# Two-part cross-attention with output projection, bias and residual

A Trainium2 kernel in Tile, and a series of changes to it. Each change is traced through the code, then its result is given.

The main loop runs over `m`, which names one of four 1024-token blocks `j` and one of five head groups `c`; iteration `m` computes step `m`'s scores and softmax and applies step `m - 1`'s probabilities to the values. TensorE does the projections, scores, value products and output projection, ScalarE copies all but the last of these out of PSUM and takes the exponential, VectorE does maxima, sums, reciprocals, 32×32 transposes and the final bias and residual add, and GpSimd subtracts the maxima and multiplies by the reciprocals. The eight PSUM banks are split into `LOW` and `HIGH`, the probabilities rotate through three `wide` buffers and one `narrow` one, and token blocks alternate between the two `xs` buffers. Key and value weights pass through five slots laid over `aTs[1]`, and `wo` later takes the place of the context `cT`. The framework records every read and write of a tile in code order and places the semaphore waits from that record.

## The reference

~~~python
import numpy as np
import jax
import jax.numpy as jnp
def _softmax(x, axis=-1):
    return jax.nn.softmax(x, axis=axis)
def _gelu(x):
    return jax.nn.gelu(x, approximate=True)
def _silu(x):
    return jax.nn.silu(x)
def _sigmoid(x):
    return jax.nn.sigmoid(x)
def _layernorm(x, axis=-1, eps=1e-05):
    m = jnp.mean(x, axis=axis, keepdims=True)
    v = jnp.var(x, axis=axis, keepdims=True)
    return (x - m) / jnp.sqrt(v + eps)
def _scatter_add(tgt, idx, src, axis=0):
    return tgt.at[idx].add(src)
def _segment_sum(src, seg, n):
    return jax.ops.segment_sum(src, seg, n)
kernel_name = 'mk_xattn_seq_d1_seqx_r2_e184a8'
def setup_inputs(seed: int=0):
    np.random.seed(seed)
    _w = jnp.asarray
    def _rec_inputs():
        import jax
        import jax.numpy as jnp
        _rk = jax.random.key(seed)
        x = -0.0001108 + 0.9999 * jax.random.normal(jax.random.fold_in(_rk, 1), (2, 2048, 640), jnp.float32)
        _lenS = 2048 - jax.random.randint(jax.random.fold_in(_rk, 7), (2,), 0, max(1, 2048 // 4) + 1, jnp.int32)
        _lenS2 = 154 - jax.random.randint(jax.random.fold_in(_rk, 8), (2,), 0, max(1, 154 // 4) + 1, jnp.int32)
        _ctx_2048P = jax.random.normal(jax.random.fold_in(_rk, 11), (2, 16, 1024), jnp.float32)
        _ctx_2048c = jax.random.dirichlet(jax.random.fold_in(_rk, 511), 0.3 * jnp.ones((16,), jnp.float32), (2, 154))
        _ctx_2048t = jnp.einsum('bsk,bkd->bsd', _ctx_2048c, _ctx_2048P)
        _ctx_2048t = _ctx_2048t * jax.lax.rsqrt(jnp.mean(jnp.square(_ctx_2048t)) + 1e-12) * 0.953939
        ctx_2048 = -0.000395056 + 1.00006 * (_ctx_2048t + 0.3 * jax.random.normal(jax.random.fold_in(_rk, 611), (2, 154, 1024), jnp.float32))
        return (x, ctx_2048)
    x, ctx_2048 = _rec_inputs()
    def _L0_xattn_setup():
        import jax, jax.numpy as jnp
        import numpy as np
        NUM_HEADS = 20
        TEXT_LEN = 77
        IP_SCALE = 1.0
        def _attend(q, k, v, sm_scale):
            scores = jnp.einsum('bhsd,bhld->bhsl', q, k) * sm_scale
            probs = jax.nn.softmax(scores, axis=-1)
            return jnp.einsum('bhsl,bhld->bhsd', probs, v)
        def _split_heads(x, h):
            b, s, c = x.shape
            return x.reshape(b, s, h, c // h).transpose(0, 2, 1, 3)
        def _merge_heads(x):
            b, h, s, d = x.shape
            return x.transpose(0, 2, 1, 3).reshape(b, s, h * d)
        key = jax.random.key(seed)
        ks = jax.random.split(key, 8)
        B, S, C, CC, L = (8, 2048, 640, 1024, TEXT_LEN + 4)
        sd_q = 1.0 / np.sqrt(C)
        sd_kv = 1.0 / np.sqrt(CC)
        return {'hidden_states': jax.random.normal(ks[0], (B, S, C), jnp.float32), 'encoder_hidden_states': jax.random.normal(ks[1], (B, L, CC), jnp.float32), 'Wq': jax.random.normal(ks[2], (C, C), jnp.float32) * sd_q, 'Wk': jax.random.normal(ks[3], (C, CC), jnp.float32) * sd_kv, 'Wv': jax.random.normal(ks[4], (C, CC), jnp.float32) * sd_kv, 'Wk_ip': jax.random.normal(ks[5], (C, CC), jnp.float32) * sd_kv, 'Wv_ip': jax.random.normal(ks[6], (C, CC), jnp.float32) * sd_kv, 'Wo': jax.random.normal(ks[7], (C, C), jnp.float32) * sd_q, 'bo': jnp.zeros((C,), jnp.float32)}
    _L0_xattn_all = _L0_xattn_setup()
    _L0_xattn_in = {k: v for k, v in _L0_xattn_all.items() if k in ('Wq', 'Wk', 'Wv', 'Wk_ip', 'Wv_ip', 'Wo', 'bo')}
    del _L0_xattn_all
    return {'x': x, 'ctx_2048': ctx_2048, 'L0_xattn_Wq': _L0_xattn_in['Wq'], 'L0_xattn_Wk': _L0_xattn_in['Wk'], 'L0_xattn_Wv': _L0_xattn_in['Wv'], 'L0_xattn_Wk_ip': _L0_xattn_in['Wk_ip'], 'L0_xattn_Wv_ip': _L0_xattn_in['Wv_ip'], 'L0_xattn_Wo': _L0_xattn_in['Wo'], 'L0_xattn_bo': _L0_xattn_in['bo']}
def reference(x, ctx_2048, L0_xattn_Wq, L0_xattn_Wk, L0_xattn_Wv, L0_xattn_Wk_ip, L0_xattn_Wv_ip, L0_xattn_Wo, L0_xattn_bo):
    import jax
    import jax.numpy as jnp
    def _L0_xattn_ref(hidden_states, encoder_hidden_states, Wq, Wk, Wv, Wk_ip, Wv_ip, Wo, bo):
        import jax, jax.numpy as jnp
        import numpy as np
        NUM_HEADS = 20
        TEXT_LEN = 77
        IP_SCALE = 1.0
        def _attend(q, k, v, sm_scale):
            scores = jnp.einsum('bhsd,bhld->bhsl', q, k) * sm_scale
            probs = jax.nn.softmax(scores, axis=-1)
            return jnp.einsum('bhsl,bhld->bhsd', probs, v)
        def _split_heads(x, h):
            b, s, c = x.shape
            return x.reshape(b, s, h, c // h).transpose(0, 2, 1, 3)
        def _merge_heads(x):
            b, h, s, d = x.shape
            return x.transpose(0, 2, 1, 3).reshape(b, s, h * d)
        residual = hidden_states
        B, S, C = hidden_states.shape
        H = NUM_HEADS
        D = C // H
        sm_scale = 1.0 / jnp.sqrt(jnp.asarray(D, hidden_states.dtype))
        text = encoder_hidden_states[:, :TEXT_LEN, :]
        ip = encoder_hidden_states[:, TEXT_LEN:, :]
        q = _split_heads(hidden_states @ Wq.T, H)
        k = _split_heads(text @ Wk.T, H)
        v = _split_heads(text @ Wv.T, H)
        out_text = _merge_heads(_attend(q, k, v, sm_scale))
        k_ip = _split_heads(ip @ Wk_ip.T, H)
        v_ip = _split_heads(ip @ Wv_ip.T, H)
        out_ip = _merge_heads(_attend(q, k_ip, v_ip, sm_scale))
        out = out_text + IP_SCALE * out_ip
        out = out @ Wo.T + bo
        return out + residual
    x = _L0_xattn_ref(x, ctx_2048, L0_xattn_Wq, L0_xattn_Wk, L0_xattn_Wv, L0_xattn_Wk_ip, L0_xattn_Wv_ip, L0_xattn_Wo, L0_xattn_bo)
    return x
_drawn_inputs = setup_inputs
def setup_inputs(seed=0):
    import zlib
    import numpy as np
    out = dict(_drawn_inputs(seed))
    spreads = {'L0_xattn_bo': (0.0, 0.1)}
    factors = {}
    for name, (base, spread) in spreads.items():
        noise = np.random.default_rng([zlib.crc32(name.encode()), seed]).standard_normal(out[name].shape)
        drawn = base * np.exp(spread * noise) if base else spread * noise
        out[name] = jnp.asarray(drawn.astype(out[name].dtype))
    for name, factor in factors.items():
        out[name] = (out[name] * factor).astype(out[name].dtype)
    return out
~~~

## The kernel

This version passes the check below.

~~~python
from contextlib import ExitStack
import concourse.bass as bass
import concourse.tile as tile
from concourse import mybir
from concourse.bass import ds, ts
from concourse._compat import with_exitstack
F32 = mybir.dt.float32
AF = mybir.ActivationFunctionType
ALU = mybir.AluOpType
AX = mybir.AxisListType
B, S, C, CC, LT = 2, 2048, 640, 1024, 154
H, D, TEXT = 20, 32, 77
IP = LT - TEXT
@with_exitstack
def kernel_body(
    ctx: ExitStack,
    tc: tile.TileContext,
    xT: bass.AP,
    ctxT: bass.AP,
    WqT: bass.AP,
    WkT: bass.AP,
    WkipT: bass.AP,
    WvT: bass.AP,
    WvipT: bass.AP,
    WoT: bass.AP,
    bo: bass.AP,
    outT: bass.AP,
):
    nc = tc.nc
    P = 128
    NC = C // P
    NCC = CC // P
    G = P // D
    TB = 512
    NH = 2
    BLK = NH * TB
    NT = BLK // P
    NBLK = B * S // BLK
    GROUPS = ((0, 3), (3, 3), (6, 2))
    L = TEXT
    assert TEXT == IP
    NK = (2 * L + D - 1) // D
    LP = NK * D
    SCALE = 1.0 / float(D) ** 0.5
    NM = NBLK * NC
    NV = NBLK * NH * NC
    OPEN = 4
    LEAD = (2, 1)
    FETCH = 3
    const = ctx.enter_context(tc.tile_pool(name="const", bufs=1))
    qpool = ctx.enter_context(tc.tile_pool(name="qpool", bufs=5))
    small = ctx.enter_context(tc.tile_pool(name="small", bufs=4))
    opool = ctx.enter_context(tc.tile_pool(name="opool", bufs=2))
    rpool = ctx.enter_context(tc.tile_pool(name="rpool", bufs=4))
    psum = ctx.enter_context(tc.tile_pool(name="psum", bufs=1, space=bass.MemoryType.PSUM))
    banks = [psum.tile([P, TB], F32, name=f"bank_{n}") for n in range(2 * G)]
    LOW, HIGH = banks[:G], banks[G:]
    turn = []
    def turn_to(half, n=G):
        turn[:] = half[:1] if n == 1 else (half[: min(n, G) - 1] + half[-1:]) * 2
    def bank():
        return turn.pop(0)
    wq = const.tile([P, NC, C], F32, name="wq")
    bo_sb = const.tile([P, NC], F32, name="bo_sb")
    kT = const.tile([P, NC, B, 2, L], F32, name="kT")
    v4 = const.tile([P, NC, G, NK, D], F32, name="v4")
    xs = [const.tile([P, NC, BLK], F32, name=f"x_{n}") for n in range(2)]
    aTs = [const.tile([P, NC, BLK], F32, name=f"aT_{n}") for n in range(2)]
    tT = const.tile([P, NT, G, NK, D], F32, name="tT")
    wide = [const.tile([P, 3, G, LP], F32, name=f"pb3_{n}") for n in range(3)]
    narrow = const.tile([P, 2, G, LP], F32, name="pb2")
    for t in wide + [narrow]:
        nc.gpsimd.memset(t[:, :, :, 2 * L :], 0.0)
    vTs = [const.tile([P, B, LP], F32, name=f"vT_{n}") for n in range(2)]
    vS = const.tile([P, NC, B, LP], F32, name="vS")
    for t in vTs:
        nc.gpsimd.memset(t[:, :, 2 * L :], 0.0)
    wo_ct = const.tile([P, NC * C], F32, name="wo_ct")
    wo = wo_ct.rearrange("p (k o) -> p k o", k=NC)
    cT = wo_ct[:, : NCC * B * LT].rearrange("p (k b t l) -> p k b t l", k=NCC, b=B, t=2)
    wslots = [aTs[1][:, n, :].rearrange("p (k o) -> p k o", k=NCC) for n in range(NC)]
    ctx.enter_context(tc.manual_schedule())
    def block_of(m):
        j, c = divmod(m, NC)
        return j, c, j * BLK // S
    wlist = [
        (src, c) for c in range(NC) for src in (WkT, WkipT, WvT, WvipT)
    ]
    loaded = []
    def load_w():
        n = len(loaded)
        if n < len(wlist):
            src, c = wlist[n]
            w = wslots[n % len(wslots)]
            nc.sync.dma_start(
                out=w, in_=src[:, ts(c, P)].rearrange("(k p) o -> p k o", p=P)
            )
            loaded.append(w)
    def project_kv(n, t):
        out = bank()[:, : B * L].rearrange("p (b l) -> p b l", b=B)
        for k in range(NCC):
            nc.tensor.matmul(
                out, loaded[n][:, k, :], cT[:, k, :, t, :], start=(k == 0), stop=(k == NCC - 1)
            )
        return out
    def project_k(c, t):
        nc.scalar.copy(kT[:, c, :, t, :], project_kv(4 * c + t, t))
        load_w()
    def project_v(c, t):
        nc.scalar.copy(vTs[c % 2][:, :, ds(t * L, L)], project_kv(4 * c + 2 + t, t))
    def square_v(c):
        nc.vector.transpose(
            vS[:, c].rearrange("p b l -> p (b l)"),
            vTs[c % 2].rearrange("p b l -> p (b l)"),
        )
    def spread_v(c, b):
        for g in range(G):
            for r in range(G):
                nc.sync.dma_start(
                    out=v4[r * D : (r + 1) * D, c, g].rearrange("p k d -> p (k d)"),
                    in_=vS[g * D : (g + 1) * D, c, b],
                )
            if b == 0 and g < 2:
                load_w()
    slices = []
    def load_x():
        if slices:
            j, h, k = slices.pop(0)
            nc.scalar.dma_start(
                out=xs[j % 2][:, k, ts(h, TB)], in_=xT[ts(k, P), ds(j * BLK + h * TB, TB)]
            )
    qTs = {}
    def queries(m, h):
        if m >= NM:
            return
        j, c, _ = block_of(m)
        pq = bank()
        for k in range(NC):
            nc.tensor.matmul(
                pq,
                wq[:, k, ts(c, P)],
                xs[j % 2][:, k, ts(h, TB)],
                start=(k == 0),
                stop=(k == NC - 1),
            )
        qT = qpool.tile([P, TB], F32, tag="qT", name=f"qT_{m}_{h}")
        nc.scalar.copy(qT, pq)
        qTs[(m, h)] = qT
    def pb_of(m, s):
        return narrow if s == 2 else wide[(2 * m + s) % 3]
    def keys_of(m, s):
        return pb_of(m, s)[:, :, :, : 2 * L]
    def rows_of(m, s):
        return keys_of(m, s).rearrange("p n g (t l) -> p (n g) t l", l=L)
    def scores(m, s, ps):
        _, c, b = block_of(m)
        first, n = GROUPS[s]
        for t in range(n):
            h, st = divmod(first + t, TB // P)
            for g in range(G):
                nc.tensor.matmul(
                    ps[g][:, ts(t, 2 * L)],
                    qTs[(m, h)][g * D : (g + 1) * D, ts(st, P)],
                    kT[g * D : (g + 1) * D, c, b].rearrange("p t l -> p (t l)"),
                    start=True,
                    stop=True,
                )
    def take(m, s, ps):
        n = GROUPS[s][1]
        for g in range(G):
            nc.scalar.copy(
                keys_of(m, s)[:, :, g], ps[g][:, : n * 2 * L].rearrange("p (n l) -> p n l", n=n)
            )
    def maxima(m, s):
        n = GROUPS[s][1] * G
        mx = small.tile([P, n, 2], F32, tag=f"mx{n}", name=f"mx_{m}_{s}")
        nc.vector.tensor_reduce(mx, rows_of(m, s), AX.X, ALU.max)
        nc.gpsimd.tensor_tensor(
            rows_of(m, s), rows_of(m, s), mx.unsqueeze(3).to_broadcast([P, n, 2, L]), ALU.subtract
        )
    def exponential(m, s):
        e = keys_of(m, s).rearrange("p n g l -> p (n g) l")
        nc.scalar.activation(e, e, AF.Exp, scale=SCALE)
    rdens = {}
    def sums(m, s):
        n = GROUPS[s][1] * G
        den = small.tile([P, n, 2], F32, tag=f"den{n}", name=f"den_{m}_{s}")
        nc.vector.tensor_reduce(den, rows_of(m, s), AX.X, ALU.add)
        rden = small.tile([P, n, 2], F32, tag=f"rden{n}", name=f"rden_{m}_{s}")
        nc.vector.reciprocal(rden, den)
        rdens[s] = rden
    def normalise(m, s):
        n = GROUPS[s][1] * G
        nc.gpsimd.tensor_tensor(
            rows_of(m, s), rows_of(m, s), rdens[s].unsqueeze(3).to_broadcast([P, n, 2, L]), ALU.mult
        )
    def soften(m, s):
        exponential(m, s)
        sums(m, s)
        normalise(m, s)
    def transpose(m, s):
        first, n = GROUPS[s]
        nc.vector.transpose(
            tT[:, first : first + n].rearrange("p n g k s -> p (n g k s)"),
            pb_of(m, s).rearrange("p n g l -> p (n g l)"),
        )
    def attend(m, pa):
        c = block_of(m)[1]
        for k in range(NK):
            for r in range(G):
                rows = slice(r * D, (r + 1) * D)
                for g in range(G):
                    nc.tensor.matmul(
                        pa[r][g * D : (g + 1) * D, : NT * D],
                        v4[rows, c, g, k, :],
                        tT[rows, :, g, k, :],
                        start=(k == 0),
                        stop=(k == NK - 1),
                    )
    def take_attention(m, pa):
        j, c, _ = block_of(m)
        rows = aTs[j % 2][:, c, :].rearrange("p (n r s) -> p r n s", n=NT, r=G)
        for r in range(G):
            nc.scalar.copy(rows[:, r], pa[r][:, : NT * D].rearrange("p (n s) -> p n s", n=NT))
    class Out:
        def __init__(self, v):
            self.v = v
            self.j, r = divmod(v, NH * NC)
            self.h, self.o = divmod(r, NC)
            self.tok = ds(self.j * BLK + self.h * TB, TB)
            self.res = self.po = None
            self.k = 0
        def fetch(self):
            if self.res is None:
                self.res = rpool.tile([P, TB], F32, tag="res", name=f"res_{self.v}")
                nc.sync.dma_start(out=self.res, in_=xT[ts(self.o, P), self.tok])
        def step(self):
            if self.po is None:
                self.po = bank()
            nc.tensor.matmul(
                self.po,
                wo[:, self.k, ts(self.o, P)],
                aTs[self.j % 2][:, self.k, ts(self.h, TB)],
                start=(self.k == 0),
                stop=(self.k == NC - 1),
            )
            self.k += 1
        def store(self):
            ot = opool.tile([P, TB], F32, tag="ot", name=f"ot_{self.v}")
            nc.vector.scalar_tensor_tensor(
                ot, self.po, bo_sb[:, self.o : self.o + 1], self.res, ALU.add, ALU.add
            )
            nc.sync.dma_start(out=outT[ts(self.o, P), self.tok], in_=ot)
    outs = [Out(v) for v in range(NV)]
    opened, finished = [], []
    attended = [0] * NBLK
    def fill(n, most=OPEN):
        while n > 0:
            o = next((o for o in opened if o.k < attended[o.j]), None)
            if o is None:
                v = len(finished) + len(opened)
                if v == NV or len(opened) == most or attended[outs[v].j] == 0:
                    return
                outs[v].fetch()
                opened.append(outs[v])
                continue
            o.step()
            n -= 1
            if o.k == NC:
                opened.remove(o)
                finished.append(o)
    stored = []
    def flush():
        for o in finished[len(stored) :]:
            o.store()
            stored.append(o)
            for o in outs[len(stored) : len(stored) + FETCH]:
                o.fetch()
    def load_wq(lo, hi):
        nc.sync.dma_start(
            out=wq[:, :, lo * P : hi * P],
            in_=WqT[:, lo * P : hi * P].rearrange("(k p) o -> p k o", p=P),
        )
    for k in range(NC):
        nc.scalar.dma_start(out=wq[:, k, :P], in_=WqT[ts(k, P), :P])
    for h in range(NH):
        for k in range(NC):
            nc.sync.dma_start(out=xs[0][:, k, ts(h, TB)], in_=xT[ts(k, P), ts(h, TB)])
    load_wq(1, 2)
    half = NCC // 2
    for k in (0, half):
        nc.sync.dma_start(
            out=wo_ct[:, ds(k * B * LT, half * B * LT)].rearrange("p (k n) -> p k n", k=half),
            in_=ctxT[ds(k * P, half * P), :].rearrange("(k p) n -> p k n", p=P),
        )
        load_w()
    load_wq(2, 3)
    load_w()
    load_w()
    load_w()
    load_wq(3, NC)
    nc.sync.dma_start(out=bo_sb, in_=bo.rearrange("(c p) -> p c", p=P))
    warm = tT[:, 0].rearrange("p g k s -> p (g k s)")[:, :P]
    nc.vector.memset(warm, 0.0)
    for _ in range(7):
        nc.tensor.matmul(LOW[0][:, :P], warm, warm, start=True, stop=True)
    turn_to(HIGH)
    for m, h in ((0, 0), (0, 1), (1, 0)):
        queries(m, h)
    turn_to(HIGH, NH)
    for t in range(2):
        project_k(0, t)
    def plan(m):
        q = [lambda h=h: queries(m + LEAD[h], h) for h in range(NH)]
        out = lambda: fill(NC)
        if m < NC:
            v = [lambda t=t: project_v(m, t) for t in range(2)]
            k = [lambda t=t: project_k(m + 1, t) for t in range(2) if m + 1 < NC]
            return q[:1] + v, k + q[1:]
        if m == NM - 1:
            return [out], [out] + [lambda: fill(NC - 1)] * OPEN
        if m == NM - 2:
            return [out], [out, q[1]]
        if m % NC == 0:
            return q, [out] * 2
        return [out, q[0]], [out, q[1]]
    def is_late(m):
        return m == NC or (m > NC and m % NC == 1)
    for m in range(NM + 1):
        j, c, _ = block_of(m)
        new = m < NM
        old = m >= 1
        after1, after2 = plan(m) if new else ([], [])
        flush()
        if new:
            for g, half in ((0, LOW), (1, HIGH)):
                scores(m, g, half)
            for g, half in ((0, LOW), (1, HIGH)):
                take(m, g, half)
        turn_to(LOW, len(after1))
        ahead = len(after1)
        if ahead > 1 and 2 < m < NM - 2:
            ahead -= 1
        short = new and (len(after1) == 1 or m == 0)
        late = is_late(m)
        if old and not late:
            transpose(m - 1, 2)
        if new:
            maxima(m, 0)
        if late:
            transpose(m - 1, 1)
        if new and not short:
            maxima(m, 1)
        if late:
            transpose(m - 1, 2)
        if m == 1 or (m >= NC and c == 0 and j + 1 < NBLK):
            slices.extend((j + 1, h, k) for h in range(NH) for k in range(NC))
        for work in after1[:ahead]:
            work()
        flush()
        if new:
            if short:
                maxima(m, 1)
            else:
                soften(m, 0)
        for work in after1[ahead:]:
            work()
        flush()
        if m < NC:
            square_v(m)
            spread_v(m, 0)
        if new:
            scores(m, 2, HIGH)
        if old:
            attend(m - 1, LOW)
        if new:
            take(m, 2, HIGH)
            maxima(m, 2)
            if short:
                soften(m, 0)
                if old:
                    take_attention(m - 1, LOW)
            soften(m, 1)
            if short:
                soften(m, 2)
        if old:
            if not short:
                take_attention(m - 1, LOW)
            attended[(m - 1) // NC] += 1
            if m == NC - 1:
                nc.scalar.dma_start(out=wo, in_=WoT.rearrange("(c p) o -> p c o", p=P))
                for o in outs[:FETCH]:
                    o.fetch()
            if (m - 1) // NC == NBLK // B - 1:
                spread_v((m - 1) % NC, 1)
        turn_to(HIGH, len(after2))
        if new:
            transpose(m, 0)
        for work in after2[:-1]:
            work()
        flush()
        if new and not short:
            soften(m, 2)
        for _ in range(4):
            load_x()
        for work in after2[-1:]:
            work()
        if m >= NC and (c == 0 or m == NM - 2):
            flush()
        if new and not is_late(m + 1):
            transpose(m, 1)
    turn_to(LOW)
    while len(finished) < NV:
        fill(NC)
        flush()
_TOKENS = ("x", "ctx_2048")
_MATS = ("L0_xattn_Wq", "L0_xattn_Wk", "L0_xattn_Wk_ip", "L0_xattn_Wv", "L0_xattn_Wv_ip", "L0_xattn_Wo")
_INS = _TOKENS + _MATS + ("L0_xattn_bo",)
def kernel(**inputs):
    import numpy as _np
    import concourse.bacc as _bacc
    import concourse.tile as _tile
    from concourse import mybir as _mybir
    from concourse.bass_utils import run_bass_kernel_spmd as _run
    nc = _bacc.Bacc("TRN2", target_bir_lowering=False, num_devices=1)
    arrays, args = {}, []
    for name in _INS:
        a = _np.asarray(inputs[name])
        if name in _TOKENS:
            a = a.reshape(-1, a.shape[-1])
        if a.ndim == 2:
            a = a.T
        a = _np.ascontiguousarray(a)
        arrays[f"in_{name}_dram"] = a
        args.append(nc.dram_tensor(f"in_{name}_dram", a.shape, _mybir.dt.from_np(a.dtype), kind="ExternalInput").ap())
    args.append(nc.dram_tensor("out_0_dram", (C, B * S), _mybir.dt.float32, kind="ExternalOutput").ap())
    with _tile.TileContext(nc) as tc:
        kernel_body(tc, *args)
    r = _run(nc, [arrays], core_ids=[0])
    got = r.results[0]["out_0_dram"]
    return _np.ascontiguousarray(got.T).reshape(B, S, C)
~~~

## The check

Each version is built for the chip and then run in the instruction-level simulator with its race detector on. The run must end, and the outputs must be finite and agree with the reference within bounds. A version can fail by a data race (a PSUM bank conflict among them), a semaphore race, a deadlock, NaN or inf, wrong values, a read of memory that it has not written, or a refusal by the build. The simulator fills memory that was never written with NaN and refuses most reads of bytes that still belong to an earlier tile. Tile gives a tile its slot at its first write; tiles of one tag take their slots in the order in which the code first writes them, while other ready work may be reordered; a deadlock over slots is found when the kernel is built.

## Change 1, to the kernel above

This one passes the check and is taken as given; a later change starts from it.

~~~diff
--- before.py
+++ after.py
@@ -300,10 +300,6 @@
     load_w()
     load_wq(3, NC)
     nc.sync.dma_start(out=bo_sb, in_=bo.rearrange("(c p) -> p c", p=P))
-    warm = tT[:, 0].rearrange("p g k s -> p (g k s)")[:, :P]
-    nc.vector.memset(warm, 0.0)
-    for _ in range(7):
-        nc.tensor.matmul(LOW[0][:, :P], warm, warm, start=True, stop=True)
     turn_to(HIGH)
     for m, h in ((0, 0), (0, 1), (1, 0)):
         queries(m, h)
@@ -325,7 +321,7 @@
             return q, [out] * 2
         return [out, q[0]], [out, q[1]]
     def is_late(m):
-        return m == NC or (m > NC and m % NC == 1)
+        return m in (NC, NM - 1) or (m > NC and m % NC == 1)
     for m in range(NM + 1):
         j, c, _ = block_of(m)
         new = m < NM
~~~

## Change 2, to the kernel above

~~~diff
--- before.py
+++ after.py
@@ -353,10 +353,11 @@
             maxima(m, 1)
         if late:
             transpose(m - 1, 2)
-        if m == 1 or (m >= NC and c == 0 and j + 1 < NBLK):
+        if c == 1 and j + 1 < NBLK:
             slices.extend((j + 1, h, k) for h in range(NH) for k in range(NC))
         for work in after1[:ahead]:
             work()
+            load_x()
         flush()
         if new:
             if short:
~~~

The change queues the next block's `x` slices whenever `c == 1` and adds a `load_x()` after each work item in `after1[:ahead]`. Two things are to be checked: whether every slice of `xs[(j + 1) % 2]` is loaded before the first `queries` call that reads it, and whether all `queries` reads of the older block in that buffer precede the loads that overwrite it.

`slices` is now filled at `m` = 1, 6 and 11, each time with ten entries, the five of half 0 first. At `m == 1`, `ahead` is 3, so three loads follow the work items and four more come from `range(4)`: seven. Iteration 2 issues the other three. Half 0 is first read by `queries(5, 0)` in iteration 3 and half 1 by `queries(5, 1)` in iteration 4. At `m` = 6 and 11, `ahead` is 1, so an iteration issues 1 + 4 loads; all ten are out by the end of iterations 7 and 12. The first readers, `queries(10, 0)` and `queries(15, 0)`, stand in iterations 8 and 13. Every load precedes its reader in the code, so each read waits for it.

The loads queued at 6 go to `xs[0]`, which held block 0. Its last reader is `queries(4, 1)`, called in iteration 3. The loads queued at 11 go to `xs[1]`, last read by `queries(9, 1)` in iteration 8. The loads queued at 1 fill `xs[1]`, which has no earlier reader. The tracked accesses hold each overwrite behind those reads.

Verdict: it passes the check.

Result: the version passed the check.

## Change 3, to the kernel above

~~~diff
--- before.py
+++ after.py
@@ -126,7 +126,7 @@
     def load_x():
         if slices:
             j, h, k = slices.pop(0)
-            nc.scalar.dma_start(
+            nc.sync.dma_start(
                 out=xs[j % 2][:, k, ts(h, TB)], in_=xT[ts(k, P), ds(j * BLK + h * TB, TB)]
             )
     qTs = {}
~~~

The change issues the `xs` loads of `load_x` from the sync queue in place of the scalar queue. Two things are to be checked: whether the sync queue's in-order waits, shared with `spread_v`, `load_w`, `fetch` and `store`, can always be satisfied, and whether each load into `xs[j % 2]` stays ordered after the buffer's earlier `queries` reads and before its later ones.

The loads run in iterations 1-3, 5-7 and 10-12, four, four and two at a time. Those of 1-3 fill parts of `xs[1]` that nothing has read yet. Those of 5-7 overwrite `xs[0]` and wait for reads no later than `queries(4, 1)`, called in iteration 3; those of 10-12 overwrite `xs[1]` and wait for reads no later than `queries(9, 1)`, called in iteration 8. These matmuls and the TensorE work ahead of them need weights, `xs` slices, `v4` copies and, for the banks that `store` frees, residual and output transfers; those on the sync queue were issued in those or earlier iterations, ahead of the load. Nothing behind the load on the sync queue is needed to satisfy its wait, so the new entries close no circle.

The dependencies come from the accesses to `xs`, whichever engine issues the transfer. Half 0 is complete in issue after the second of each three iterations, and `queries(5, 0)`, `queries(10, 0)` and `queries(15, 0)` come in iterations 3, 8 and 13. Half 1 is read one iteration later. Each reader waits for the full semaphore increment, which the Trainium skill, "DMA: Bandwidth & Descriptors", states means that the data has landed.

Verdict: it passes the check.

Result: the version passed the check.

## Change 4, on top of change 1

~~~diff
--- before.py
+++ after.py
@@ -102,10 +102,10 @@
             nc.tensor.matmul(
                 out, loaded[n][:, k, :], cT[:, k, :, t, :], start=(k == 0), stop=(k == NCC - 1)
             )
+        load_w()
         return out
     def project_k(c, t):
         nc.scalar.copy(kT[:, c, :, t, :], project_kv(4 * c + t, t))
-        load_w()
     def project_v(c, t):
         nc.scalar.copy(vTs[c % 2][:, :, ds(t * L, L)], project_kv(4 * c + 2 + t, t))
     def square_v(c):
@@ -120,13 +120,11 @@
                     out=v4[r * D : (r + 1) * D, c, g].rearrange("p k d -> p (k d)"),
                     in_=vS[g * D : (g + 1) * D, c, b],
                 )
-            if b == 0 and g < 2:
-                load_w()
     slices = []
     def load_x():
         if slices:
             j, h, k = slices.pop(0)
-            nc.scalar.dma_start(
+            nc.sync.dma_start(
                 out=xs[j % 2][:, k, ts(h, TB)], in_=xT[ts(k, P), ds(j * BLK + h * TB, TB)]
             )
     qTs = {}
@@ -335,7 +333,7 @@
                 take(m, g, half)
         turn_to(LOW, len(after1))
         ahead = len(after1)
-        if ahead > 1 and 2 < m < NM - 2:
+        if ahead > 1 and 2 < m < NM - 2 and c > 0:
             ahead -= 1
         short = new and (len(after1) == 1 or m == 0)
         late = is_late(m)
@@ -349,10 +347,11 @@
             maxima(m, 1)
         if late:
             transpose(m - 1, 2)
-        if m == 1 or (m >= NC and c == 0 and j + 1 < NBLK):
+        if c == 1 and j + 1 < NBLK:
             slices.extend((j + 1, h, k) for h in range(NH) for k in range(NC))
         for work in after1[:ahead]:
             work()
+            load_x()
         flush()
         if new:
             if short:
@@ -361,6 +360,7 @@
                 soften(m, 0)
         for work in after1[ahead:]:
             work()
+            load_x()
         flush()
         if m < NC:
             square_v(m)
@@ -377,16 +377,10 @@
                 if old:
                     take_attention(m - 1, LOW)
             soften(m, 1)
-            if short:
-                soften(m, 2)
         if old:
             if not short:
                 take_attention(m - 1, LOW)
             attended[(m - 1) // NC] += 1
-            if m == NC - 1:
-                nc.scalar.dma_start(out=wo, in_=WoT.rearrange("(c p) o -> p c o", p=P))
-                for o in outs[:FETCH]:
-                    o.fetch()
             if (m - 1) // NC == NBLK // B - 1:
                 spread_v((m - 1) % NC, 1)
         turn_to(HIGH, len(after2))
@@ -394,17 +388,19 @@
             transpose(m, 0)
         for work in after2[:-1]:
             work()
+            load_x()
         flush()
-        if new and not short:
+        if new:
             soften(m, 2)
-        for _ in range(4):
-            load_x()
         for work in after2[-1:]:
             work()
+            load_x()
         if m >= NC and (c == 0 or m == NM - 2):
             flush()
         if new and not is_late(m + 1):
             transpose(m, 1)
+        if m == NC - 1:
+            nc.sync.dma_start(out=wo, in_=WoT.rearrange("(c p) o -> p c o", p=P))
     turn_to(LOW)
     while len(finished) < NV:
         fill(NC)
~~~

The change moves `load_w()` into `project_kv`, spreads `load_x()` on the sync queue over the work items, reschedules `soften(m, 2)` and the `wo` load, and drops the early `fetch` calls. Two things are to be checked: whether every `xs` slice is loaded before the `queries` call that reads it, and whether each `load_w()` refills a slot of `wslots` whose weights `project_kv` has already consumed.

Ten slices are queued at `m` = 1, 6 and 11, half 0 first, and one `load_x()` follows each work item. Iteration 1 has 3 + 3 items and issues six loads; iteration 2 issues the other four. `queries(5, 0)` stands in iteration 3. Iterations 6 to 17 have 2 + 2 items each: four loads in 6, four in 7, and the last two among the `after1` items of 8. `queries(10, 0)` in iteration 8 needs half 0, complete in 7; `queries(10, 1)` is in iteration 9. Iterations 11 to 14 repeat these counts for block 3. The overwritten blocks were last read in iterations 3 and 8.

The prologue loads weights 0 to 4 into the five slots. `project_kv` is called for `n` = 0, 1, 2, ... in sequence, and its `load_w()` after the matmuls of `n` loads weight `n + 5` into slot `n % 5`, the one just consumed. The call for `n` = 14 loads the last, number 19.

`wo` overwrites `cT` at the end of iteration 4, after its last reader `project_v(4, 1)`, and `fill` still fetches each `res` before opening an output. That load and the `xs` loads wait on the sync queue for TensorE reads that stand earlier in the code, and `soften(m, 2)` still precedes `transpose(m, 2)`, which stands in iteration `m + 1`.

Verdict: it passes the check.

Result: the version passed the check.
